# A change to a kernel

A Trainium2 kernel in raw Bass. Each change is traced through the code before it is run; then its result is given, and at the end why.

## The inputs

The reference program's inputs, by name, type and shape:

~~~text
x: float32 [16, 112, 256]
ctx_512: float32 [16, 375, 128]
L0_xattn_Wq: float32 [256, 256]
L0_xattn_bq: float32 [256]
L0_xattn_Wk: float32 [128, 256]
L0_xattn_bk: float32 [256]
L0_xattn_Wv: float32 [128, 256]
L0_xattn_bv: float32 [256]
L0_ffn_weight: float8_e4m3fn [256, 256]
L0_ffn_weight_scale: float32 []
L0_ffn_bias: float32 [256]
~~~

## The kernel

This version passes the check below.

~~~python
import concourse.bass as bass
from concourse import mybir
from contextlib import ExitStack
B, Q, DX = 16, 112, 256
K, DC = 375, 128
KP, KJ = 125, 3
PAIRS = B // 2
XC = DX // 128
FP8_MAX = 448.0
EPS = 1e-5
AMAX_FLOOR = 1e-12
CENTRE = -float(DX)
PAST = 2
XB_AT = ((), (0,), (1, 2), (3,), (4, 5), (6,), (7,)) + ((),) * 6
GROUPS = (range(0, 1), range(1, 2), range(2, 3), range(3, 4), range(4, 6), range(6, PAIRS))
def pairs_in(g):
    return slice(GROUPS[g].start, GROUPS[g].stop)
X_WHOLE = range(2, PAIRS - 1)
def x_landed(g):
    return 16 * sum(2 if n in X_WHOLE else 1 for n in GROUPS[g])
def groups_with(p):
    return sum(1 for pairs in GROUPS if pairs.start <= p.n)
class Pair:
    def __init__(self, half, k):
        self.half, self.k = half, k
    def back(self, pairs):
        return Pair(self.half, self.k - pairs)
    @property
    def n(self):
        return 2 * self.half + self.k
    @property
    def side(self):
        return self.k % 2
    @property
    def turn(self):
        return self.half + self.k // 2
    def exists(self):
        return not isinstance(self.half, int) or 0 <= self.n < PAIRS
def count(p, per=1, h=None, before=0):
    return 2 * per * p.half + (per * (p.k + PAST) + (per if h is None else h + 1) - before)
def xattn_ffn_kernel(nc, x, ctx, ctx_t, wq_t, wk_t, wv, bq, bv, w_t, w_scale, bias, out):
    fp32, bf16 = mybir.dt.float32, mybir.dt.bfloat16
    u8, u16, u32 = mybir.dt.uint8, mybir.dt.uint16, mybir.dt.uint32
    ALU, ACT, AX = mybir.AluOpType, mybir.ActivationFunctionType, mybir.AxisListType
    stack = ExitStack()
    with stack:
        def sb(name, shape, dt=fp32):
            return stack.enter_context(nc.sbuf_tensor(name, shape, dt))
        def ps(name, shape, dt=fp32):
            return stack.enter_context(nc.psum_tensor(name, shape, dt))
        def sem(name):
            return stack.enter_context(nc.semaphore(name))
        ident = sb("ident", [128, 128])
        ident_b = sb("ident_b", [128, 128], bf16)
        warm = sb("warm", [128, 512], bf16)
        wq_ts = sb("wq_ts", [128, XC, DX])
        wk_ts = sb("wk_ts", [128, XC, DC])
        bq_s = sb("bq_s", [128, XC])
        wqk = sb("wqk", [128, XC, DC])
        bqk = sb("bqk", [128, 1])
        wv_s = sb("wv_s", [128, DX])
        bv_b = sb("bv_b", [Q, DX])
        bias_b = sb("bias_b", [Q, DX])
        ws_s = sb("ws_s", [Q, 1])
        ws_neg = sb("ws_neg", [Q, 1])
        eps_s = sb("eps_s", [Q, 1])
        w8 = sb("w8", [128, XC, DX], u8)
        w_bits = sb("w_bits", [128, XC, DX], u16)
        w_mag = sb("w_mag", [128, XC, DX], u16)
        w_sign = sb("w_sign", [128, XC, DX], u16)
        w_sub = sb("w_sub", [128, XC, DX], bf16)
        w_abs = sb("w_abs", [128, XC, DX], bf16)
        w_b = sb("w_b", [128, XC, DX], bf16)
        x_s = sb("x_s", [128, PAIRS, 2, DX])
        ctx_s = sb("ctx_s", [128, PAIRS, 2, KJ, DC])
        ctx_ts = sb("ctx_ts", [DC, PAIRS, 2, K])
        stats_1 = sb("stats_1", [Q, PAIRS, 2, 6])
        moments_1 = sb("moments_1", [Q, PAIRS, 2, 2])
        log_var_1 = sb("log_var_1", [Q, PAIRS, 2])
        rstd_1 = sb("rstd_1", [Q, PAIRS, 2])
        neg_mean_1 = sb("neg_mean_1", [Q, PAIRS, 2])
        def two(name, shape, dt=fp32):
            return [sb(f"{name}_{i}", shape, dt) for i in range(2)]
        xn = two("xn", [Q, 2, DX])
        xn_t = two("xn_t", [128, XC, 2 * Q])
        tq_t = two("tq_t", [DC, 2, Q])
        xb = sb("xb", [Q, PAIRS, 2, DX])
        x1 = two("x1", [Q, 2, DX])
        x1b = two("x1b", [Q, 2, DX])
        sum_2 = two("sum_2", [Q, 2])
        xc = two("xc", [Q, 2, DX])
        square_sum = two("square_sum", [Q, 2])
        log_var_2 = two("log_var_2", [Q, 2])
        rstd_2 = two("rstd_2", [Q, 2])
        abs_max = two("abs_max", [Q, 2])
        q_step = two("q_step", [Q, 2])
        q_scale = two("q_scale", [Q, 2])
        out_scale = two("out_scale", [Q, 2])
        magnitude = two("magnitude", [Q, 2, DX], bf16)
        magic = two("magic", [Q, 2, DX], bf16)
        shifted = two("shifted", [Q, 2, DX])
        quant = two("quant", [Q, 2, DX], bf16)
        quant_t = two("quant_t", [128, XC, 2, Q], bf16)
        out_s = two("out_s", [Q, 2, DX])
        neg_max = sb("neg_max", [Q, 4])
        row_sum = sb("row_sum", [Q, 4])
        row_inv = sb("row_inv", [Q, 4])
        probs = two("probs", [Q, K])
        probs_t = two("probs_t", [KP, KJ, Q])
        pc_t = two("pc_t", [DC, Q])
        squares = sb("squares", [Q, DX])
        ps_x = ps("ps_x", [128, 512])
        ps_s = [ps(f"ps_s{i}", [128, 512]) for i in range(2)]
        ps_p = ps("ps_p", [128, 512])
        ps_o = [ps(f"ps_o{i}", [128, 512]) for i in range(2)]
        ps_q = ps("ps_q", [128, 1024], bf16)
        ps_f = ps("ps_f", [128, 512])
        wqk_in, bq_in, wv_in, w8_in = sem("wqk_in"), sem("bq_in"), sem("wv_in"), sem("w8_in")
        bv_in, bias_in, ws_in = sem("bv_in"), sem("bias_in"), sem("ws_in")
        x_in = [sem(f"x_in{i}") for i in range(len(GROUPS))]
        stats_ready, moments_ready = sem("stats_ready"), sem("moments_ready")
        neg_mean_1_ready = sem("neg_mean_1_ready")
        log_var_1_ready, rstd_1_ready = sem("log_var_1_ready"), sem("rstd_1_ready")
        ctx_in = [sem(f"ctx_in{i}") for i in range(PAIRS)]
        ctx_t_in = [sem(f"ctx_t_in{i}") for i in range(PAIRS)]
        stored = [sem(f"stored{i}") for i in range(2)]
        ident_set, ident_ready, wqk_made, wqk_ready = sem("ident_set"), sem("ident_ready"), sem("wqk_made"), sem("wqk_ready")
        eps_ready, ws_ready, w_step = sem("eps_ready"), sem("ws_ready"), sem("w_step")
        warm_set, second_quant_ready, first_xn_ready = sem("warm_set"), sem("second_quant_ready"), sem("first_xn_ready")
        counted = {"dve": [], "act": [], "pool": [], "pe": []}
        def counting(engine, name, per=1):
            counted[engine].append((sem(name), per))
            return counted[engine][-1][0]
        def start_counts(engine, name):
            for s, per in counted[name]:
                engine.sem_inc(s, PAST * per)
        pc_ready = counting("dve", "pc_ready", 2)
        max_ready = counting("dve", "max_ready", 2)
        inv_ready = counting("dve", "inv_ready")
        x1_ready = counting("dve", "x1_ready", 2)
        abs_max_ready = counting("dve", "abs_max_ready")
        q_step_ready = counting("dve", "q_step_ready")
        q_scale_ready = counting("dve", "q_scale_ready")
        out_scale_ready = counting("dve", "out_scale_ready")
        magic_ready = counting("dve", "magic_ready")
        shifted_ready = counting("dve", "shifted_ready", 2)
        out_ready = counting("dve", "out_ready", 2)
        xt_ready = counting("act", "xt_ready")
        tq_ready = counting("act", "tq_ready")
        probs_ready = counting("act", "probs_ready", 2)
        probs_t_ready = counting("act", "probs_t_ready", 2)
        square_sum_ready = counting("act", "square_sum_ready", 2)
        log_var_2_ready = counting("act", "log_var_2_ready")
        rstd_2_ready = counting("act", "rstd_2_ready")
        magnitude_ready = counting("act", "magnitude_ready", 2)
        quant_t_ready = counting("act", "quant_t_ready")
        xn_ready = counting("pool", "xn_ready")
        xb_ready = counting("pool", "xb_ready")
        xc_ready = counting("pool", "xc_ready", 2)
        x1b_ready = counting("pool", "x1b_ready")
        quant_ready = counting("pool", "quant_ready")
        xt_made = counting("pe", "xt_made")
        tq_made = counting("pe", "tq_made")
        scores_made = counting("pe", "scores_made", 2)
        probs_t_made = counting("pe", "probs_t_made", 2)
        pc_made = counting("pe", "pc_made", 2)
        attn_made = counting("pe", "attn_made", 2)
        quant_t_made = counting("pe", "quant_t_made")
        linear_made = counting("pe", "linear_made")
        ctx_rows = ctx.rearrange("(n h) (p j) d -> n p h j d", h=2, j=KJ)
        ctx_flat = ctx.rearrange("b k d -> (b k) d")
        ctx_cols = ctx_t.rearrange("(n h) d k -> n d h k", h=2)
        x_flat = x.rearrange("b q d -> (b q) d")
        x_all = x.rearrange("(n h) q d -> q n h d", h=2)
        out_rows = out.rearrange("(n h) q d -> n q h d", h=2)
        KP0 = 112
        LAST_LAG = 5
        def pipeline(engine, steps):
            for u in range(PAIRS + LAST_LAG):
                steps(Pair(0, u))
        def in_step(u, n):
            return isinstance(u.half, int) and u.n == n
        def is_last(p):
            return isinstance(p.half, int) and p.n == PAIRS - 1
        def run(stage, p, *h):
            if p.exists():
                stage(p, *h)
        block = stack.enter_context(nc.Block())
        @block.sync
        def _(sp):
            def load_x(g):
                for n in GROUPS[g]:
                    if n not in X_WHOLE:
                        sp.dma_start(x_s[0:Q, n], x_all[:, n]).then_inc(x_in[g], 16)
                    else:
                        for h in range(2):
                            first = (2 * n + h) * Q
                            sp.dma_start(x_s[:, n, h], x_flat[first:first + 128]).then_inc(x_in[g], 16)
            def load_ctx_t(n):
                sp.dma_start(ctx_ts[:, n], ctx_cols[n]).then_inc(ctx_t_in[n], 16)
            def load_ctx(n):
                if n < PAIRS - 1:
                    for h in range(2):
                        first = (2 * n + h) * K
                        sp.dma_start(ctx_s[:, n, h], ctx_flat[first:first + 128 * KJ].rearrange("(p j) d -> p j d", j=KJ))\
                            .then_inc(ctx_in[n], 16)
                    return
                sp.dma_start(ctx_s[0:KP0, n], ctx_rows[n, 0:KP0]).then_inc(ctx_in[n], 16)
                sp.dma_start(ctx_s[KP0:KP, n], ctx_rows[n, KP0:KP]).then_inc(ctx_in[n], 16)
            def store(p):
                sp.wait_ge(out_ready, count(p, 2))
                sp.dma_start(out_rows[p.n], out_s[p.side][:]).then_inc(stored[p.side], 16)
            load_x(0)
            sp.dma_start(wk_ts[:], wk_t.rearrange("(c p) n -> p c n", p=128)).then_inc(wqk_in, 16)
            sp.dma_start(wq_ts[:], wq_t.rearrange("(c p) n -> p c n", p=128)).then_inc(wqk_in, 16)
            sp.dma_start(bq_s[:], bq).then_inc(bq_in, 16)
            load_x(1)
            load_ctx_t(0)
            load_x(2)
            sp.dma_start(bv_b[:], bv.rearrange("(a n) -> a n", a=1).broadcast_to([Q, DX])).then_inc(bv_in, 16)
            load_ctx(0)
            load_x(3)
            sp.dma_start(wv_s[:], wv).then_inc(wv_in, 16)
            sp.dma_start(w8[:], w_t.rearrange("(c p) n -> p c n", p=128)).then_inc(w8_in, 16)
            load_ctx_t(1)
            load_ctx(1)
            load_x(4)
            load_ctx_t(2)
            load_ctx(2)
            load_x(5)
            sp.dma_start(bias_b[:], bias.rearrange("(a n) -> a n", a=1).broadcast_to([Q, DX])).then_inc(bias_in, 16)
            sp.dma_start(ws_s[:], w_scale.broadcast_to([Q, 1])).then_inc(ws_in, 16)
            for n in range(3, PAIRS):
                load_ctx_t(n)
                load_ctx(n)
            for n in range(PAIRS):
                store(Pair(0, n))
            for i in range(2):
                sp.wait_ge(stored[i], 16 * (1 + PAIRS // 2))
        @block.gpsimd
        def _(pool):
            def normalise_1(p):
                pool.wait_ge(neg_mean_1_ready, groups_with(p))
                pool.wait_ge(rstd_1_ready, groups_with(p))
                pool.wait_ge(xt_made, count(p.back(2)))
                for h in range(1 if p.n == 0 else 2):
                    last = pool.tensor_scalar(xn[p.side][:, h], x_s[0:Q, p.n, h], neg_mean_1[:, p.n, h:h + 1],
                                              rstd_1[:, p.n, h:h + 1], ALU.add, ALU.mult)
                last.then_inc(xn_ready, 1)
            def add_bv(p):
                pool.wait_ge(bv_in, 16)
                pool.wait_ge(x_in[groups_with(p) - 1], x_landed(groups_with(p) - 1))
                pool.tensor_tensor(xb[:, p.n], x_s[0:Q, p.n], bv_b[:].unsqueeze(1).broadcast_to([Q, 2, DX]),
                                   ALU.add).then_inc(xb_ready, 1)
            def centre_2(p, h):
                pool.wait_ge(x1_ready, count(p, 2, h))
                pool.wait_ge(square_sum_ready, count(p.back(2), 2))
                pool.wait_ge(shifted_ready, count(p.back(2), 2))
                pool.tensor_scalar(xc[p.side][:, h], x1[p.side][:, h], CENTRE, sum_2[p.side][:, h:h + 1],
                                   ALU.mult, ALU.add).then_inc(xc_ready, 1)
            def add_bias(p):
                pool.wait_ge(bias_in, 16)
                pool.wait_ge(x1_ready, count(p, 2))
                pool.wait_ge(out_ready, count(p.back(2), 2))
                pool.tensor_tensor(x1b[p.side][:], x1[p.side][:], bias_b[:].unsqueeze(1).broadcast_to([Q, 2, DX]),
                                   ALU.add).then_inc(x1b_ready, 1)
            def unshift(p):
                batches = 1 if is_last(p) else 2
                pool.wait_ge(shifted_ready, count(p, 2, batches - 1))
                pool.wait_ge(quant_t_made, count(p.back(2)))
                pool.tensor_tensor(quant[p.side][:, 0:batches], shifted[p.side][:, 0:batches],
                                   magic[p.side][:, 0:batches], ALU.subtract).then_inc(quant_ready, 1)
            def steps(u):
                run(centre_2, u.back(4), 0)
                run(centre_2, u.back(4), 1)
                run(unshift, u.back(5))
                run(add_bias, u.back(5))
                run(normalise_1, u)
                for n in XB_AT[u.n]:
                    add_bv(Pair(0, n))
            start_counts(pool, "pool")
            for m in (ident, ident_b):
                pool.memset(m[:], 0.0).then_inc(ident_set, 1)
            for n, m in enumerate((ident, ident_b)):
                pool.wait_ge(ident_set, n + 1)
                pool.affine_select(out=m[:], in_=m[:], compare_op=ALU.not_equal, fill=1.0, base=0,
                                   pattern=[[-1, 128]], channel_multiplier=1).then_inc(ident_ready, 1)
            pipeline(pool, steps)
        @block.scalar
        def _(act):
            def take_rstd_1(g):
                act.wait_ge(moments_ready, g + 1)
                act.activation(log_var_1[:, pairs_in(g)], moments_1[:, pairs_in(g), :, 1], ACT.Ln,
                               bias=eps_s[:, 0:1]).then_inc(log_var_1_ready, 1)
                act.wait_ge(log_var_1_ready, g + 1)
                act.activation(rstd_1[:, pairs_in(g)], log_var_1[:, pairs_in(g)], ACT.Exp,
                               scale=-0.5).then_inc(rstd_1_ready, 1)
            def evict_wqk():
                act.wait_ge(wqk_made, 1)
                act.activation(wqk[:], ps_s[0][:, 0:XC * DC], ACT.Copy).then_inc(wqk_ready, 1)
            def evict_bqk():
                act.wait_ge(wqk_made, 2)
                act.activation(bqk[:], ps_s[1][:, 0:1], ACT.Copy).then_inc(wqk_ready, 1)
            def evict_xt(p):
                act.wait_ge(xt_made, count(p))
                act.wait_ge(tq_made, count(p.back(2)))
                act.activation(xn_t[p.side][:], ps_x[:, 0:XC * 2 * Q], ACT.Copy).then_inc(xt_ready, 1)
            def evict_tq(p):
                act.wait_ge(tq_made, count(p))
                act.wait_ge(wqk_ready, 2)
                act.wait_ge(scores_made, count(p.back(2), 2))
                act.activation(tq_t[p.side][:], ps_x[:, 0:2 * Q], ACT.Identity, bias=bqk[:, 0:1]).then_inc(tq_ready, 1)
            def exp(p, h):
                slot = 2 * p.side + h
                act.wait_ge(max_ready, count(p, 2, h))
                act.wait_ge(probs_t_made, count(p.back(1), 2, h))
                act.activation(probs[h][:], ps_s[h][0:Q, 0:K], ACT.Exp, bias=neg_max[:, slot:slot + 1],
                               accum_out=row_sum[:, slot:slot + 1]).then_inc(probs_ready, 1)
            def evict_probs_t(p, h):
                act.wait_ge(probs_t_made, count(p, 2, h))
                act.wait_ge(pc_made, count(p.back(1), 2, h))
                act.activation(probs_t[h][:], ps_p[0:KP, 0:KJ * Q], ACT.Copy).then_inc(probs_t_ready, 1)
            def sum_squares(p, h):
                act.wait_ge(xc_ready, count(p, 2, h))
                act.wait_ge(square_sum_ready, count(p, 2, h, before=1))
                act.activation(squares[:], xc[p.side][:, h], ACT.Square,
                               accum_out=square_sum[p.side][:, h:h + 1]).then_inc(square_sum_ready, 1)
            def take_log_2(p):
                act.wait_ge(square_sum_ready, count(p, 2))
                act.activation(log_var_2[p.side][:], square_sum[p.side][:], ACT.Ln, bias=eps_s[:, 0:1],
                               scale=1.0 / (DX * CENTRE * CENTRE)).then_inc(log_var_2_ready, 1)
            def take_rstd_2(p):
                act.wait_ge(log_var_2_ready, count(p))
                act.wait_ge(out_scale_ready, count(p.back(2)))
                act.activation(rstd_2[p.side][:], log_var_2[p.side][:], ACT.Exp, scale=-0.5).then_inc(rstd_2_ready, 1)
            def take_magnitude(p, h):
                act.wait_ge(q_scale_ready, count(p))
                act.wait_ge(magic_ready, count(p.back(2)))
                act.activation(magnitude[p.side][:, h], xc[p.side][:, h], ACT.Abs,
                               scale=q_scale[p.side][:, h:h + 1]).then_inc(magnitude_ready, 1)
            def evict_quant_t(p):
                act.wait_ge(quant_t_made, count(p))
                act.wait_ge(linear_made, count(p.back(2)))
                act.activation(quant_t[p.side][:], ps_q[:, 0:XC * 2 * Q], ACT.Copy).then_inc(quant_t_ready, 1)
            def steps(u):
                if in_step(u, 0):
                    take_rstd_1(0)
                    evict_wqk()
                run(exp, u.back(1), 0)
                run(take_log_2, u.back(3))
                run(take_rstd_2, u.back(4))
                run(evict_xt, u)
                if in_step(u, 0):
                    evict_bqk()
                    take_rstd_1(1)
                run(evict_probs_t, u.back(1), 0)
                run(exp, u.back(1), 1)
                run(evict_quant_t, u.back(4))
                run(evict_tq, u)
                if in_step(u, 0):
                    take_rstd_1(2)
                if in_step(u, 1):
                    take_rstd_1(3)
                if in_step(u, 2):
                    take_rstd_1(4)
                if in_step(u, 4):
                    take_rstd_1(5)
                run(sum_squares, u.back(2), 0)
                run(sum_squares, u.back(2), 1)
                run(evict_probs_t, u.back(1), 1)
                run(take_magnitude, u.back(2), 0)
                run(take_magnitude, u.back(2), 1)
            act.preload_act_table_set("natural_log_exp_and_others")
            start_counts(act, "act")
            act.wait_ge(eps_ready, 1)
            pipeline(act, steps)
        @block.vector
        def _(dve):
            def take_moments_1(g):
                dve.wait_ge(x_in[g], x_landed(g))
                for n in GROUPS[g]:
                    for h in range(2):
                        last = dve.bn_stats(stats_1[:, n, h], x_s[0:Q, n, h])
                last.then_inc(stats_ready, 1)
                dve.wait_ge(stats_ready, g + 1)
                for n in GROUPS[g]:
                    for h in range(2):
                        last = dve.bn_aggr(moments_1[:, n, h], stats_1[:, n, h])
                last.then_inc(moments_ready, 1)
                dve.wait_ge(moments_ready, g + 1)
                dve.tensor_scalar(neg_mean_1[:, pairs_in(g)], moments_1[:, pairs_in(g), :, 0], -1.0, None,
                                  ALU.mult).then_inc(neg_mean_1_ready, 1)
            def normalise_first_second():
                dve.wait_ge(neg_mean_1_ready, 1)
                dve.wait_ge(rstd_1_ready, 1)
                dve.tensor_scalar(xn[0][:, 1], x_s[0:Q, 0, 1], neg_mean_1[:, 0, 1:2], rstd_1[:, 0, 1:2],
                                  ALU.add, ALU.mult).then_inc(first_xn_ready, 1)
            def evict_pc(p, h):
                dve.wait_ge(pc_made, count(p, 2, h))
                dve.wait_ge(attn_made, count(p.back(1), 2, h))
                dve.tensor_copy(pc_t[h][:], ps_o[h][:, 0:Q]).then_inc(pc_ready, 1)
            def row_max(p, h):
                slot = 2 * p.side + h
                dve.wait_ge(scores_made, count(p, 2, h))
                dve.tensor_reduce(neg_max[:, slot:slot + 1], ps_s[h][0:Q, 0:K], AX.X, ALU.max,
                                  negate=True).then_inc(max_ready, 1)
            def invert_sums(p):
                at = slice(2 * p.side, 2 * p.side + 2)
                dve.wait_ge(probs_ready, count(p, 2))
                dve.reciprocal(row_inv[:, at], row_sum[:, at]).then_inc(inv_ready, 1)
            def residual_1(p, h):
                slot = 2 * p.side + h
                dve.wait_ge(attn_made, count(p, 2, h))
                dve.wait_ge(inv_ready, count(p))
                dve.wait_ge(xb_ready, count(p))
                dve.wait_ge(xc_ready, count(p.back(2), 2))
                dve.wait_ge(x1b_ready, count(p.back(2)))
                dve.scalar_tensor_tensor(x1[p.side][:, h], ps_o[h][0:Q, DC:DC + DX], row_inv[:, slot:slot + 1],
                                         xb[:, p.n, h], ALU.mult, ALU.add,
                                         accum_out=sum_2[p.side][:, h:h + 1]).then_inc(x1_ready, 1)
            def take_abs_max(p):
                dve.wait_ge(xc_ready, count(p, 2))
                dve.tensor_reduce(abs_max[p.side][:], xc[p.side][:], AX.X, ALU.max,
                                  apply_absolute_value=True).then_inc(abs_max_ready, 1)
            def take_q_step(p):
                dve.wait_ge(abs_max_ready, count(p))
                dve.tensor_scalar(q_step[p.side][:], abs_max[p.side][:], -CENTRE * AMAX_FLOOR * EPS ** 0.5,
                                  1.0 / FP8_MAX, ALU.max, ALU.mult).then_inc(q_step_ready, 1)
            def take_q_scale(p):
                dve.wait_ge(q_step_ready, count(p))
                dve.wait_ge(magnitude_ready, count(p.back(2), 2))
                dve.reciprocal(q_scale[p.side][:], q_step[p.side][:]).then_inc(q_scale_ready, 1)
            def take_out_scale(p):
                dve.wait_ge(rstd_2_ready, count(p))
                dve.scalar_tensor_tensor(out_scale[p.side][:], q_step[p.side][:], ws_neg[:, 0:1], rstd_2[p.side][:],
                                         ALU.mult, ALU.mult).then_inc(out_scale_ready, 1)
            def take_magic(p):
                dve.wait_ge(magnitude_ready, count(p, 2))
                dve.wait_ge(quant_ready, count(p.back(2)))
                dve.tensor_scalar(magic[p.side][:], magnitude[p.side][:], 1.5 * 2.0 ** -6, 2.0 ** 20,
                                  ALU.max, ALU.mult).then_inc(magic_ready, 1)
            def shift(p, h):
                dve.wait_ge(magic_ready, count(p))
                dve.scalar_tensor_tensor(shifted[p.side][:, h], xc[p.side][:, h], q_scale[p.side][:, h:h + 1],
                                         magic[p.side][:, h], ALU.mult, ALU.add).then_inc(shifted_ready, 1)
            def unshift_second(p):
                dve.wait_ge(shifted_ready, count(p, 2))
                dve.wait_ge(quant_t_made, count(p.back(2)))
                dve.tensor_tensor(quant[p.side][:, 1], shifted[p.side][:, 1], magic[p.side][:, 1],
                                  ALU.subtract).then_inc(second_quant_ready, 1)
            def residual_2(p, h):
                dve.wait_ge(linear_made, count(p))
                dve.wait_ge(x1b_ready, count(p))
                dve.wait_ge(out_scale_ready, count(p))
                dve.wait_ge(stored[p.side], 16 * (p.turn + 1))
                dve.scalar_tensor_tensor(out_s[p.side][:, h], ps_f[0:Q, h * DX:(h + 1) * DX],
                                         out_scale[p.side][:, h:h + 1], x1b[p.side][:, h],
                                         ALU.mult, ALU.add).then_inc(out_ready, 1)
            def after_step(i):
                dve.wait_ge(w_step, i)
            def decode_weights():
                dve.wait_ge(w8_in, 16)
                dve.tensor_copy(w_bits[:], w8[:]).then_inc(w_step, 1)
                after_step(1)
                dve.tensor_scalar(w_mag[:], w_bits[:], 0x7F, 4, ALU.bitwise_and, ALU.logical_shift_left).then_inc(w_step, 1)
                dve.tensor_scalar(w_sign[:], w_bits[:], 0x80, 8, ALU.bitwise_and, ALU.logical_shift_left).then_inc(w_step, 1)
                after_step(2)
                dve.tensor_scalar(w_sub[:], w_mag[:], 7.0 * 2 ** 4, 2.0 ** -13, ALU.min, ALU.mult).then_inc(w_step, 1)
            def finish_weights():
                after_step(4)
                dve.scalar_tensor_tensor(w_abs[:], w_mag[:].bitcast(bf16), 2.0 ** 120, w_sub[:],
                                         ALU.mult, ALU.max).then_inc(w_step, 1)
                after_step(5)
                dve.tensor_tensor(w_b[:].bitcast(u16), w_abs[:].bitcast(u16), w_sign[:],
                                  ALU.bitwise_or).then_inc(w_step, 1)
            def scale_weight_scale():
                dve.wait_ge(ws_in, 16)
                dve.tensor_scalar(ws_neg[:], ws_s[:], 1.0 / CENTRE, None, ALU.mult).then_inc(ws_ready, 1)
                dve.wait_ge(ws_ready, 1)
            def steps(u):
                if in_step(u, 0):
                    take_moments_1(0)
                    normalise_first_second()
                    take_moments_1(1)
                    take_moments_1(2)
                run(residual_2, u.back(4), 0)
                run(row_max, u, 0)
                run(row_max, u, 1)
                if in_step(u, 0):
                    take_moments_1(3)
                    decode_weights()
                run(residual_2, u.back(4), 1)
                run(take_magic, u.back(2))
                run(evict_pc, u.back(1), 1)
                run(residual_1, u.back(1), 0)
                run(shift, u.back(2), 0)
                run(residual_1, u.back(1), 1)
                run(shift, u.back(2), 1)
                if is_last(u.back(2)):
                    unshift_second(u.back(2))
                run(invert_sums, u)
                if in_step(u, 1):
                    take_moments_1(4)
                if in_step(u, 2):
                    scale_weight_scale()
                    finish_weights()
                if in_step(u, 3):
                    take_moments_1(5)
                run(take_out_scale, u.back(3))
                run(take_abs_max, u.back(1))
                run(evict_pc, u, 0)
                run(take_q_step, u.back(1))
                run(take_q_scale, u.back(1))
            dve.memset(warm[:], 0.0).then_inc(warm_set, 1)
            start_counts(dve, "dve")
            for i in range(2):
                dve.sem_inc(stored[i], 16)
            dve.memset(eps_s[:], EPS).then_inc(eps_ready, 1)
            pipeline(dve, steps)
        @block.tensor
        def _(pe):
            def keep_warm(products):
                for _ in range(products):
                    pe.matmul(ps_f[:], warm[:, 0:128], warm[:], start=True, stop=True)
            def transpose_x(p):
                pe.wait_ge(xn_ready, count(p))
                if p.n == 0:
                    pe.wait_ge(first_xn_ready, 1)
                pe.wait_ge(tq_ready, count(p.back(1)))
                for c in range(XC):
                    for h in range(2):
                        at = (2 * c + h) * Q
                        last = pe.transpose(ps_x[:, at:at + Q], xn[p.side][:, h, 128 * c:128 * (c + 1)], ident[0:Q, 0:Q])
                last.then_inc(xt_made, 1)
            def project(p):
                pe.wait_ge(wqk_ready, 1)
                pe.wait_ge(xt_ready, count(p))
                for c in range(XC):
                    last = pe.matmul(ps_x[:, 0:2 * Q], wqk[:, c], xn_t[p.side][:, c], start=c == 0, stop=c == XC - 1)
                last.then_inc(tq_made, 1)
            def score(p, h):
                pe.wait_ge(tq_ready, count(p))
                pe.wait_ge(ctx_t_in[p.n], 16)
                pe.wait_ge(probs_ready, count(p.back(1), 2, h))
                pe.matmul(ps_s[h][0:Q, 0:K], tq_t[p.side][:, h], ctx_ts[:, p.n, h], start=True, stop=True)\
                    .then_inc(scores_made, 1)
            def transpose_probs(p, h):
                pe.wait_ge(probs_ready, count(p, 2, h))
                pe.wait_ge(probs_t_ready, count(p, 2, h, before=1))
                for j in range(KJ):
                    last = pe.transpose(ps_p[0:KP, j * Q:(j + 1) * Q], probs[h][:, j * KP:(j + 1) * KP], ident[0:Q, 0:Q])
                last.then_inc(probs_t_made, 1)
            def attend(p, h):
                pe.wait_ge(probs_t_ready, count(p, 2, h))
                pe.wait_ge(ctx_in[p.n], 32)
                pe.wait_ge(x1_ready, count(p.back(1), 2, h))
                for j in range(KJ):
                    last = pe.matmul(ps_o[h][:, 0:Q], ctx_s[0:KP, p.n, h, j], probs_t[h][:, j], start=j == 0, stop=j == KJ - 1)
                last.then_inc(pc_made, 1)
            def value(p, h):
                pe.wait_ge(wv_in, 16)
                pe.wait_ge(pc_ready, count(p, 2, h))
                pe.matmul(ps_o[h][0:Q, DC:DC + DX], pc_t[h][:], wv_s[:], start=True, stop=True).then_inc(attn_made, 1)
            def transpose_quant(p):
                pe.wait_ge(quant_ready, count(p))
                if is_last(p):
                    pe.wait_ge(second_quant_ready, 1)
                pe.wait_ge(quant_t_ready, count(p.back(1)))
                for c in range(XC):
                    for h in range(2):
                        at = (2 * c + h) * Q
                        last = pe.transpose(ps_q[:, at:at + Q], quant[p.side][:, h, 128 * c:128 * (c + 1)], ident_b[0:Q, 0:Q])
                last.then_inc(quant_t_made, 1)
            def linear(p):
                pe.wait_ge(w_step, 6)
                pe.wait_ge(quant_t_ready, count(p))
                pe.wait_ge(out_ready, count(p.back(1), 2))
                for h in range(2):
                    for c in range(XC):
                        last = pe.matmul(ps_f[0:Q, h * DX:(h + 1) * DX], quant_t[p.side][:, c, h], w_b[:, c],
                                         start=c == 0, stop=c == XC - 1)
                last.then_inc(linear_made, 1)
            def steps(u):
                run(score, u.back(1), 0)
                run(score, u.back(1), 1)
                run(transpose_x, u)
                if in_step(u, 0):
                    make_bqk()
                    keep_warm(2)
                run(attend, u.back(2), 1)
                run(value, u.back(2), 0)
                run(transpose_quant, u.back(4))
                run(transpose_probs, u.back(1), 0)
                run(value, u.back(2), 1)
                run(project, u)
                if in_step(u, 0):
                    keep_warm(1)
                run(attend, u.back(1), 0)
                run(transpose_probs, u.back(1), 1)
                run(linear, u.back(4))
            def make_bqk():
                pe.wait_ge(bq_in, 16)
                for e in range(XC):
                    last = pe.matmul(ps_s[1][:, 0:1], wk_ts[:, e], bq_s[:, e:e + 1], start=e == 0, stop=e == XC - 1)
                last.then_inc(wqk_made, 1)
            start_counts(pe, "pe")
            pe.wait_ge(warm_set, 1)
            keep_warm(7)
            pe.wait_ge(wqk_in, 32)
            for i in range(XC):
                for e in range(XC):
                    last = pe.matmul(ps_s[0][:, i * DC:(i + 1) * DC], wq_ts[:, e, 128 * i:128 * (i + 1)], wk_ts[:, e],
                                     start=e == 0, stop=e == XC - 1)
            last.then_inc(wqk_made, 1)
            pe.wait_ge(ident_ready, 2)
            pipeline(pe, steps)
def kernel(x, ctx_512, L0_xattn_Wq, L0_xattn_bq, L0_xattn_Wk, L0_xattn_bk, L0_xattn_Wv, L0_xattn_bv,
           L0_ffn_weight, L0_ffn_weight_scale, L0_ffn_bias):
    import numpy as np
    import concourse.bacc as bacc
    from concourse.bass_utils import run_bass_kernel_spmd
    ctx = np.asarray(ctx_512)
    arrays = {
        "x": np.asarray(x),
        "ctx": ctx,
        "ctx_t": ctx.reshape(B, KP, KJ, DC).transpose(0, 3, 2, 1).reshape(B, DC, K),
        "wq_t": np.asarray(L0_xattn_Wq).T,
        "wk_t": np.asarray(L0_xattn_Wk).T,
        "wv": np.asarray(L0_xattn_Wv),
        "bq": np.asarray(L0_xattn_bq).reshape(XC, 128).T,
        "bv": np.asarray(L0_xattn_bv),
        "w_t": np.asarray(L0_ffn_weight).T.view(np.uint8),
        "w_scale": np.asarray(L0_ffn_weight_scale).reshape(1, 1),
        "bias": np.asarray(L0_ffn_bias),
    }
    arrays = {f"in_{k}": np.ascontiguousarray(v) for k, v in arrays.items()}
    nc = bacc.Bacc("TRN2", target_bir_lowering=False, num_devices=1)
    args = [nc.dram_tensor(k, v.shape, mybir.dt.from_np(v.dtype), kind="ExternalInput").ap() for k, v in arrays.items()]
    args.append(nc.dram_tensor("out_0", (B, Q, DX), mybir.dt.float32, kind="ExternalOutput").ap())
    xattn_ffn_kernel(nc, *args)
    return run_bass_kernel_spmd(nc, [arrays], core_ids=[0]).results[0]["out_0"]
~~~

## The check

Each version is built for the chip and then run in the instruction-level simulator with its race detector on. The run must end, and the outputs must be finite and agree with the reference within bounds. A version can fail by a data race, a semaphore race, a deadlock, NaN or inf, wrong values, a read of memory that it has not written, or a refusal by the build. The simulator fills memory that was never written with NaN and refuses most reads of bytes that still belong to an earlier tile.

## Change 1, to the kernel above

~~~diff
--- before.py
+++ after.py
@@ -11,7 +11,7 @@
 AMAX_FLOOR = 1e-12
 CENTRE = -float(DX)
 PAST = 2
-XB_AT = ((), (0,), (1, 2), (3,), (4, 5), (6,), (7,)) + ((),) * 6
+XB_AT = ((), (0,), (1, 2), (3,), (4, 5), (6,), (7,)) + ((),) * 7
 GROUPS = (range(0, 1), range(1, 2), range(2, 3), range(3, 4), range(4, 6), range(6, PAIRS))
 def pairs_in(g):
     return slice(GROUPS[g].start, GROUPS[g].stop)
@@ -134,14 +134,14 @@
         def start_counts(engine, name):
             for s, per in counted[name]:
                 engine.sem_inc(s, PAST * per)
-        pc_ready = counting("dve", "pc_ready", 2)
+        pc_ready = [counting("act", "pc_ready_0"), counting("act", "pc_ready_1")]
         max_ready = counting("dve", "max_ready", 2)
         inv_ready = counting("dve", "inv_ready")
         x1_ready = counting("dve", "x1_ready", 2)
         abs_max_ready = counting("dve", "abs_max_ready")
         q_step_ready = counting("dve", "q_step_ready")
         q_scale_ready = counting("dve", "q_scale_ready")
-        out_scale_ready = counting("dve", "out_scale_ready")
+        out_scale_ready = counting("pool", "out_scale_ready")
         magic_ready = counting("dve", "magic_ready")
         shifted_ready = counting("dve", "shifted_ready", 2)
         out_ready = counting("dve", "out_ready", 2)
@@ -174,7 +174,7 @@
         x_all = x.rearrange("(n h) q d -> q n h d", h=2)
         out_rows = out.rearrange("(n h) q d -> n q h d", h=2)
         KP0 = 112
-        LAST_LAG = 5
+        LAST_LAG = 6
         def pipeline(engine, steps):
             for u in range(PAIRS + LAST_LAG):
                 steps(Pair(0, u))
@@ -258,6 +258,15 @@
                 pool.wait_ge(shifted_ready, count(p.back(2), 2))
                 pool.tensor_scalar(xc[p.side][:, h], x1[p.side][:, h], CENTRE, sum_2[p.side][:, h:h + 1],
                                    ALU.mult, ALU.add).then_inc(xc_ready, 1)
+            def take_out_scale(p):
+                pool.wait_ge(ws_ready, 1)
+                pool.wait_ge(rstd_2_ready, count(p))
+                pool.wait_ge(q_step_ready, count(p))
+                pool.wait_ge(out_ready, count(p.back(2), 2))
+                for h in range(2):
+                    last = pool.tensor_scalar(out_scale[p.side][:, h:h + 1], q_step[p.side][:, h:h + 1], ws_neg[:, 0:1],
+                                              rstd_2[p.side][:, h:h + 1], ALU.mult, ALU.mult)
+                last.then_inc(out_scale_ready, 1)
             def add_bias(p):
                 pool.wait_ge(bias_in, 16)
                 pool.wait_ge(x1_ready, count(p, 2))
@@ -271,6 +280,7 @@
                 pool.tensor_tensor(quant[p.side][:, 0:batches], shifted[p.side][:, 0:batches],
                                    magic[p.side][:, 0:batches], ALU.subtract).then_inc(quant_ready, 1)
             def steps(u):
+                run(take_out_scale, u.back(6))
                 run(centre_2, u.back(4), 0)
                 run(centre_2, u.back(4), 1)
                 run(unshift, u.back(5))
@@ -320,6 +330,10 @@
                 act.wait_ge(probs_t_made, count(p, 2, h))
                 act.wait_ge(pc_made, count(p.back(1), 2, h))
                 act.activation(probs_t[h][:], ps_p[0:KP, 0:KJ * Q], ACT.Copy).then_inc(probs_t_ready, 1)
+            def evict_pc(p, h):
+                act.wait_ge(pc_made, count(p, 2, h))
+                act.wait_ge(attn_made, count(p.back(1), 2, h))
+                act.activation(pc_t[h][:], ps_o[h][:, 0:Q], ACT.Copy).then_inc(pc_ready[h], 1)
             def sum_squares(p, h):
                 act.wait_ge(xc_ready, count(p, 2, h))
                 act.wait_ge(square_sum_ready, count(p, 2, h, before=1))
@@ -353,6 +367,7 @@
                 if in_step(u, 0):
                     evict_bqk()
                     take_rstd_1(1)
+                run(evict_pc, u.back(2), 1)
                 run(evict_probs_t, u.back(1), 0)
                 run(exp, u.back(1), 1)
                 run(evict_quant_t, u.back(4))
@@ -368,6 +383,7 @@
                 run(sum_squares, u.back(2), 0)
                 run(sum_squares, u.back(2), 1)
                 run(evict_probs_t, u.back(1), 1)
+                run(evict_pc, u.back(1), 0)
                 run(take_magnitude, u.back(2), 0)
                 run(take_magnitude, u.back(2), 1)
             act.preload_act_table_set("natural_log_exp_and_others")
@@ -395,10 +411,6 @@
                 dve.wait_ge(rstd_1_ready, 1)
                 dve.tensor_scalar(xn[0][:, 1], x_s[0:Q, 0, 1], neg_mean_1[:, 0, 1:2], rstd_1[:, 0, 1:2],
                                   ALU.add, ALU.mult).then_inc(first_xn_ready, 1)
-            def evict_pc(p, h):
-                dve.wait_ge(pc_made, count(p, 2, h))
-                dve.wait_ge(attn_made, count(p.back(1), 2, h))
-                dve.tensor_copy(pc_t[h][:], ps_o[h][:, 0:Q]).then_inc(pc_ready, 1)
             def row_max(p, h):
                 slot = 2 * p.side + h
                 dve.wait_ge(scores_made, count(p, 2, h))
@@ -430,10 +442,6 @@
                 dve.wait_ge(q_step_ready, count(p))
                 dve.wait_ge(magnitude_ready, count(p.back(2), 2))
                 dve.reciprocal(q_scale[p.side][:], q_step[p.side][:]).then_inc(q_scale_ready, 1)
-            def take_out_scale(p):
-                dve.wait_ge(rstd_2_ready, count(p))
-                dve.scalar_tensor_tensor(out_scale[p.side][:], q_step[p.side][:], ws_neg[:, 0:1], rstd_2[p.side][:],
-                                         ALU.mult, ALU.mult).then_inc(out_scale_ready, 1)
             def take_magic(p):
                 dve.wait_ge(magnitude_ready, count(p, 2))
                 dve.wait_ge(quant_ready, count(p.back(2)))
@@ -491,7 +499,6 @@
                     decode_weights()
                 run(residual_2, u.back(4), 1)
                 run(take_magic, u.back(2))
-                run(evict_pc, u.back(1), 1)
                 run(residual_1, u.back(1), 0)
                 run(shift, u.back(2), 0)
                 run(residual_1, u.back(1), 1)
@@ -506,9 +513,7 @@
                     finish_weights()
                 if in_step(u, 3):
                     take_moments_1(5)
-                run(take_out_scale, u.back(3))
                 run(take_abs_max, u.back(1))
-                run(evict_pc, u, 0)
                 run(take_q_step, u.back(1))
                 run(take_q_scale, u.back(1))
             dve.memset(warm[:], 0.0).then_inc(warm_set, 1)
@@ -559,7 +564,7 @@
                 last.then_inc(pc_made, 1)
             def value(p, h):
                 pe.wait_ge(wv_in, 16)
-                pe.wait_ge(pc_ready, count(p, 2, h))
+                pe.wait_ge(pc_ready[h], count(p))
                 pe.matmul(ps_o[h][0:Q, DC:DC + DX], pc_t[h][:], wv_s[:], start=True, stop=True).then_inc(attn_made, 1)
             def transpose_quant(p):
                 pe.wait_ge(quant_ready, count(p))
~~~

### Trace

1. Hunks in order.
- `XB_AT` gets a fourteenth entry.
- `pc_ready` becomes two semaphores, started by ACT.
- `out_scale_ready` moves to Pool's start list.
- `LAST_LAG` goes from 5 to 6.
- Pool gains `take_out_scale` (reads `q_step`, `ws_neg`, `rstd_2`; writes `out_scale`), run first in its step on `u.back(6)`.
- ACT gains `evict_pc` (`ps_o[h]` to `pc_t[h]`), for half 1 of `u.back(2)` after `evict_xt`, and for half 0 of `u.back(1)` after `evict_probs_t` of half 1.
- DVE loses both functions and their three calls.
- `value` waits on `pc_ready[h]`.

2. Loop bounds. `range(PAIRS + LAST_LAG)` gives u = 0..13. `XB_AT` has 7 + 7 = 14 entries, so index 13 is legal and empty. At u = 13 Pool runs pair 7 through `back(6)`; every other call fails `exists()`. At u = 6 Pool runs pair 0. All eight pairs are covered once.

3. Semaphore values. Each `pc_ready[h]` starts at 2 and rises by 1 per pair; `value` asks `count(p)` = n + 3, so 3 for pair 0, 6 for pair 3, 10 for pair 7. Each has one increment per pair, all on ACT. `out_scale_ready` starts at 2 from Pool, then one increment per pair: 3 to 10. DVE and ACT waits use the same formula. The added wait `out_ready >= count(p.back(2), 2)` is 2 for pair 0 against a start of 4, and 6 for pair 2, reached after both halves of pair 0. No count is off.

4. Operand legality. Pool's operands are all SBUF fp32: `[Q,1]` input, two `[Q,1]` pointer scalars of one dtype, the form `normalise_1` uses. No PSUM operand goes to Pool. ACT reads PSUM fp32 `[128,112]` and writes SBUF `[128,112]`; Copy is present in every table set. The product is still q_step · ws_neg · rstd_2.

5. Who writes Pool's inputs first? `ws_neg`: DVE step 2, closed by `pool.wait_ge(ws_ready, 1)`. `rstd_2` and `q_step` have their own count waits. The first half's Pool instruction carries no increment, but each Q7 core runs its shares in order and completion needs all eight, so the second's increment covers both.

6. Overwrites. `out_scale[side]` for pair p is read by `residual_2(p)`; Pool's rewrite for p+2 waits `out_ready` for p. `rstd_2[side]` is rewritten after `act.wait_ge(out_scale_ready, count(p.back(2)))`. Does anything guard `q_step[side]`? `take_q_step(p+2)` sits in DVE step p+3 and waits only `abs_max_ready`, while Pool reads q_step of p in its step p+6. Formerly DVE order together with the wait on `abs_max_ready` protected this. Now `abs_max_ready` of p+2 follows `dve.wait_ge(xc_ready, count(p, 2))` for p+2, and `centre_2(p+2)` runs in Pool step p+6, immediately after `run(take_out_scale, u.back(6))` for p. For p = 0: pool step 6 issues out_scale(0), then centre_2(2,0), centre_2(2,1); the increment of the latter comes after every core finished the former. The overwrite is ordered, through Pool's order and xc_ready.

7. That ordering makes a new dependence: centre_2(p+2) now waits for `rstd_2_ready` of p. Could that be a cycle? ACT issues take_rstd_2(p) near the start of step p+4, while sum_squares(p+2) is later in that step. Before rstd_2(0) in ACT step 4 come exp(3,0), needing row_max(3,0) in DVE step 3 ahead of take_abs_max(2), and ACT step 3's tail: sum_squares(1) (pool step 5) and take_magnitude(1) (q_scale(1), DVE step 2). row_max(3,0) needs score(3,0), PE step 4; PE step 3 needs exp(2,1) and x1(1), both DVE step 2 or earlier. No edge returns to DVE's take_abs_max(2). A middle pair p = 3: rstd_2(3) additionally needs out_scale(1) from pool step 7, which needs rstd_2(1) in ACT step 5. Acyclic.

8. `residual_2(p)` in DVE step p+4 needs out_scale(p), pool step p+6. Before it Pool runs step p+5: centre_2(p+1) from x1(p+1) (DVE step p+2), unshift(p) (DVE step p+2), add_bias(p), normalise_1(p+5) needing xt_made(p+3) (PE step p+3). For p = 1, normalise_1(6) needs moments in DVE step 3 and rstd in ACT step 4, both before DVE step 5. Last: out_scale(7) in pool step 13 needs rstd_2(7) in ACT step 11 and out_ready(5) in DVE step 9, whose out_scale(5) is pool step 11. It ends.

9. The move of `evict_pc`. For half 1, PE step p+2 runs attend(p,1), value(p,0), transpose_quant(p-2), transpose_probs(p+1,0), value(p,1). ACT step p+2 runs exp(p+1,0), log, rstd, evict_xt(p+2), evict_pc(p,1). evict_xt needs transpose_x(p+2), issued before attend(p,1); exp needs score and row_max(p+1,0), which precedes residual_1(p,·) in DVE step p+1. value(p,0) needs evict_pc(p,0) from ACT step p+1. For half 0, its pc_made comes from attend(p,0) in PE step p+1, and evict_probs_t(p,1) ahead of it needs transpose_probs(p,1), next on PE, whose exp(p,1) is earlier on ACT. The sum_squares(p-1) ahead of it needs x1(p-1), DVE step p, and pool step p+3 with rstd_2(p-3) from ACT step p+1's start. No cycle.

10. PSUM banks of `ps_o[h]`. ACT reads after pc_made; PE's value waits pc_ready[h]; DVE's residual_1 waits attn_made; attend of the next pair waits x1_ready. PE, ACT, PE and DVE alternate strictly. `pc_t[h]` is rewritten only after `attn_made` of the previous pair and the same half; value order (p,0),(p,1) makes counts 2n+5 and 2n+6 exact.

11. Waits removed from DVE: pc_made, attn_made, rstd_2_ready. row_max is guarded by scores_made, whose PE wait on probs_ready covers old `neg_max` reads. `row_sum` is rewritten after max_ready of p+2, which DVE issues after invert_sums(p). residual_1 has its own attn_made wait. Nothing leaned on the removed ones.

12. The forecast is a pass. The riskiest new access is Pool's read of `q_step` against DVE's rewrite two pairs later; it closes by `run(take_out_scale, u.back(6))` ahead of `centre_2` and `dve.wait_ge(xc_ready, count(p, 2))`. A cycle missed in the long dependence chains is the residual risk.

Verdict before the run: it passes the check (chance of passing: 85 in 100).

### Result

The version passed the check.

## Why change 1 passed

A near version deadlocked:

~~~text
DeadlockException: Deadlock detected!
simulate(): machine quiescent with 5 timeline(s) still parked — deadlock:
  Core 0: DVE is stuck at I-1181 (EventSemaphore, just before kernel.py:464): out_scale_ready (Sem154) is 9 and must be >= 10. Everything found on this core that adds to it has run; PL I-350 (TensorScalarPtr, kernel.py:267) is the last in program order.
  Core 0: SP is stuck at I-112 (DMACopy, kernel.py:212): out_ready (Sem157) is 18 and must be >= 20. DVE I-1182 (TensorScalarPtr, kernel.py:464) would add 1, but comes 1 instruction after I-1181, where DVE is stuck; 1 more instruction would add to it.
[cut]
~~~

From that version to this one:

~~~diff
--- before.py
+++ after.py
@@ -12,5 +12,5 @@
 CENTRE = -float(DX)
 PAST = 2
-XB_AT = ((), (0,), (1, 2), (3,), (4, 5), (6,), (7,)) + ((),) * 6
+XB_AT = ((), (0,), (1, 2), (3,), (4, 5), (6,), (7,)) + ((),) * 7
 GROUPS = (range(0, 1), range(1, 2), range(2, 3), range(3, 4), range(4, 6), range(6, PAIRS))
 def pairs_in(g):
@@ -175,5 +175,5 @@
         out_rows = out.rearrange("(n h) q d -> n q h d", h=2)
         KP0 = 112
-        LAST_LAG = 5
+        LAST_LAG = 6
         def pipeline(engine, steps):
             for u in range(PAIRS + LAST_LAG):
~~~

The easiest place to break was the last trip. Pool now runs `run(take_out_scale, u.back(6))`, so pair 7 is reached only at u = 13. `range(PAIRS + LAST_LAG)` with `LAST_LAG = 6` ends at 13, so the call is issued. `XB_AT[u.n]` has 7 + 7 = 14 entries, so index 13 is legal and empty.

The near version keeps `LAST_LAG = 5`, so u stops at 12 and `back(6)` stops at pair 6. `out_scale_ready` is then 2 + 7 = 9, while `residual_2` of pair 7 asks `count(p)` = 10. The message prints exactly 9 and 10, and says that everything which adds to it has run. `out_ready` stays at 4 + 14 = 18 against the 20 that the last store needs.

The other risk is `q_step`: Pool reads pair p while DVE later rewrites the same side for p+2. DVE first waits for `xc_ready` of p+2, which `centre_2` raises after `take_out_scale` of p on Pool. That order comes from the code and the Trainium skill's GPSIMD page: a core takes its next instruction only after its own share, and completion needs all eight. All these operands start at partition 0.

The deciding rule, from the code, is that the trip count must cover the largest lag of any stage.

On a chip. No chip run of this version is shown, and a pass in the simulator leaves that open.

The trace in hindsight. The forecast was right. Step 2 decided it: u = 0..13, with pair 7 at u = 13. That trip is the one that the near version lacks. Step 6 closed the other real risk.

Step 7 has one false phrase: "PE step 3 needs exp(2,1) and x1(1), both DVE step 2 or earlier". `exp` of pair 2, half 1, is an ACT instruction in ACT step 3; only its input `row_max` is in DVE step 2. The conclusion stands.

The passed run settles step 12's doubt about a cycle missed in the long chains, for the simulator. Whether raising `LAST_LAG` without lengthening `XB_AT` fails with an index error was not run; by the code `XB_AT[13]` would be out of range.

To carry over. When a stage of a software pipeline moves to a larger lag, check that the trip count reaches its last pair, that every table indexed by the trip is long enough, and what now orders its reads before the buffer's rewrite two pairs later.
